# A change to a kernel

A Trainium2 kernel in raw Bass. Each change is traced through the code before it is run; then its result is given, and at the end why.

## The inputs

The reference program's inputs, by name, type and shape:

~~~text
x: float32 [16, 128, 512]
ctx_2048: float32 [16, 128, 512]
mask_BxS2_ik0: int32 [16, 128]
mask_Bx1xSxS2_ff0: float32 [16, 1, 128, 128]
L0_xattn_Wg: float32 [64, 128]
L0_xattn_bg: float32 [64]
L0_xattn_Wtheta: float32 [64, 128]
L0_xattn_btheta: float32 [64]
L0_xattn_Wphi: float32 [64, 128]
L0_xattn_bphi: float32 [64]
L0_xattn_Wz: float32 [128, 64]
L0_xattn_bz: float32 [128]
L0_xattn_gamma: float32 [128]
L0_xattn_beta: float32 [128]
L1_xattn_q_w: float32 [512, 512]
L1_xattn_q_b: float32 [512]
L1_xattn_kv_w: float32 [512, 1024]
L1_xattn_kv_b: float32 [1024]
L1_xattn_out_w: float32 [512, 512]
L1_xattn_out_b: float32 [512]
L1_xattn_postnorm_w: float32 [512]
L1_xattn_mlp_w1: float32 [512, 2048]
L1_xattn_mlp_b1: float32 [2048]
L1_xattn_mlp_w2: float32 [2048, 512]
L1_xattn_mlp_b2: float32 [512]
L2_xattn_ln1_w: float32 [512]
L2_xattn_ln1_b: float32 [512]
L2_xattn_ln2_w: float32 [512]
L2_xattn_ln2_b: float32 [512]
L2_xattn_maa_x: float32 [512]
L2_xattn_maa_w1: float32 [512, 160]
L2_xattn_maa_w2: float32 [5, 32, 512]
L2_xattn_maa_stack: float32 [1, 5, 512]
L2_xattn_time_decay: float32 [512]
L2_xattn_td_w1: float32 [512, 64]
L2_xattn_td_w2: float32 [64, 512]
L2_xattn_u: float32 [32, 16, 1]
L2_xattn_Wr: float32 [512, 512]
L2_xattn_Wk: float32 [512, 512]
L2_xattn_Wv: float32 [512, 512]
L2_xattn_Wg: float32 [512, 512]
L2_xattn_Wo: float32 [512, 512]
L2_xattn_gn_w: float32 [512]
L2_xattn_gn_b: float32 [512]
L2_xattn_ffn_maa_k: float32 [512]
L2_xattn_ffn_maa_r: float32 [512]
L2_xattn_Wfk: float32 [512, 512]
L2_xattn_Wfr: float32 [512, 512]
L2_xattn_Wfv: float32 [512, 512]
L3_xattn_Wq: float32 [512, 512]
L3_xattn_bq: float32 [512]
L3_xattn_Wk: float32 [512, 128]
L3_xattn_bk: float32 [128]
L3_xattn_Wv: float32 [512, 128]
L3_xattn_bv: float32 [128]
L3_xattn_Wo: float32 [512, 512]
L3_xattn_bo: float32 [512]
L3_xattn_gamma: float32 [512]
L3_xattn_beta: float32 [512]
~~~

## The kernel

This version passes the check below. Parts that the changes do not touch are left out, as marked.

~~~python
from contextlib import ExitStack
import concourse.bass as bass
from concourse import mybir
F32 = mybir.dt.float32
F32R = mybir.dt.float32r
I32 = mybir.dt.int32
ALU = mybir.AluOpType
ACT = mybir.ActivationFunctionType
AX = mybir.AxisListType
B = 16
P = 128
D = 512
NC = D // P
# ... lines 14 to 16 left out
H2, D2 = 32, 16
# ... lines 18 to 32 left out
        self.ready, self.free, self.banks, self.per_batch = ready, free, banks, per_batch
# ... lines 34 to 43 left out
        self.bank = self.banks[self.n % len(self.banks)]
# ... lines 45 to 64 left out
        self.ready, self.free, self.bank, self.front, self.loop = ready, free, bank, front, loop
# ... lines 66 to 71 left out
        self.ready, self.free, self.bank = lane.ready, lane.free, lane.bank
        self.claim, self.made, self.read = before + 1, before + 1, before + 2
def layer0(nc, a, PS, sem, C, cols, rows, rows1, ident, hsum, halfs, s_const, s_ident, bn, load_x1, load_ctx1, l0_out,
           weights1, s_w1, ctxT, s_ctx):
    stats, mv, bnt, s_bnv = bn
    with ExitStack() as ctx:
# ... lines 78 to 105 left out
        S = {k: (sem(f"l0_{k}_psum_ready"), sem(f"l0_{k}_psum_free")) for k in rings}
        def ring(k):
            return Ring(*S[k], *rings[k])
        with nc.Block() as block:
            @block.sync
            def _(sp):
# ... lines 112 to 115 left out
                for n in range(2):
                    sp.dma_start(w0[:, n * P:(n + 1) * P].rearrange("p (two o) -> p two o", two=2),
                                 a["w0"][:, n, :].unsqueeze(1).to_broadcast([P, 2, CI])).then_inc(s_w0, 16)
# ... lines 119 to 123 left out
                sp.dma_start(rows[:, :, :], a["rows"].unsqueeze(0).to_broadcast([P, len(ROWS) - ROWS1, D])).then_inc(s_hsum, 16)
                sp.dma_start(rows1[:, :, :], a["rows1"].unsqueeze(0).to_broadcast([P, ROWS1, D])).then_inc(s_hsum, 16)
# ... lines 126 to 392 left out
def layer1(nc, a, PS, sem, C, R, cols_of, ident, halfs, bn_scale, bn_shift, bn, inputs, load_x, load_ctx, loaded, l1_out,
# ... lines 394 to 409 left out
    with ExitStack() as ctx:
# ... lines 411 to 473 left out
        S = {k: (sem(f"l1_{k}_psum_ready"), sem(f"l1_{k}_psum_free")) for k in rings}
# ... lines 475 to 489 left out
        with nc.Block() as block:
# ... lines 491 to 619 left out
            def _(pe):
# ... lines 621 to 625 left out
                def claim(u):
                    pe.wait_ge(u.free, u.claim)
                    return PS[u.bank]
# ... lines 629 to 827 left out
            def _(act):
# ... lines 829 to 839 left out
                def made(u):
                    act.wait_ge(u.ready, u.made)
                    return PS[u.bank]
# ... lines 843 to 852 left out
                def copy_q(i):
                    u = slot(i, "q")
                    ps = made(u)
                    for c in range(NC):
                        ac = nc.scalar.activation(qT[:, c, :], ps[:, c * P:(c + 1) * P], ACT.Identity, bias=C("q_b", c))
                    ac.then_inc(u.free, 1)
                def copy_k(i, half):
                    u = slot(i, f"k{half}")
                    ps = made(u)
                    for e in range(2):
                        c = 2 * half + e
                        ac = nc.scalar.activation(kT[:, c, :], ps[:, e * 256:(e + 1) * 256], ACT.Identity, bias=C("k_b", c))
                    ac.then_inc(u.free, 1)
# ... lines 866 to 869 left out
                def gelu(i, j):
                    u = slot(i + 1, f"h{j}")
                    ps = made(u)
                    for f in range(4):
                        ac = nc.scalar.activation(gT[:, 4 * j + f, :], ps[:, f * P:(f + 1) * P], ACT.Gelu_apprx_tanh,
                                                  bias=C("b1", 4 * j + f))
                    ac.then_inc(u.free, 1)
                def exps(i, g):
                    act.wait_ge(SR.free, SR.read(i, g + 1))
                    for h in pair(g):
                        ac = nc.scalar.activation(probs[:, h, :], probs[:, h, :], ACT.Exp, bias=nmax[:, h:h + 1],
                                                  scale=-1.0, accum_out=rsum[:, h:h + 1])
                    ac.then_inc(s_exp, 1)
# ... lines 883 to 925 left out
                def first_copy(k):
                    act.wait_ge(s_turn0, k + 1)
                    for e in range(2):
                        h = HH + 2 * k + e
                        ac = nc.scalar.activation(probsT[:, :, :, h, :], PS[k][:, 2 * e * P:(2 * e + 2) * P]
                                                  .rearrange("p (n a i) -> p n a i", n=NK, i=D1), ACT.Copy)
                    ac.then_inc(s_copy0, 1)
# ... lines 933 to 952 left out
                for c in range(NC):
                    ac = nc.scalar.activation(xaT2[:, c, 1:P + 1], PS[0][:, c * P:(c + 1) * P], ACT.Identity,
                                              bias=C("ln1_b", c), scale=C("ln1_w", c))
                ac.then_inc(s_xa2, 1)
# ... lines 957 to 959 left out
            def _(dve):
                SR, O = (ring(k) for k in "so")
                dve.wait_ge(s_ones, 1)
                def batch_norm_factors():
# ... lines 964 to 967 left out
                    nc.vector.tensor_scalar(bn_scale[:, :], bnt[:, 1:2], C("bn_gamma"), None, ALU.mult).then_inc(s_bnv, 1)
# ... lines 969 to 986 left out
                def normalise(i, half):
# ... lines 988 to 991 left out
                    for k in range(HH * half, HH * half + HH, 2):
                        nc.vector.tensor_tensor(probs[:, k:k + 2, :], probs[:, k:k + 2, :],
                                                rinv[:, k:k + 2].unsqueeze(2).to_broadcast([P, 2, NK * P]), ALU.mult).then_inc(s_norm, 1)
# ... lines 995 to 1004 left out
                def attention(i):
# ... lines 1006 to 1008 left out
                    nc.vector.tensor_tensor(attnT[:, :, :], PS[b][:, :].rearrange("p (c t) -> p c t", c=NC),
                                            cols_of("v_b").unsqueeze(2).to_broadcast([P, NC, P]), ALU.add).then_inc(O.free, 1)
# ... lines 1011 to 1017 left out
                def rms_norm(i):
                    dve.wait_ge(s_ss, i + 1)
                    nc.vector.tensor_scalar(ms[:, :], ss[:, :], 1.0 / D, 1e-6, ALU.mult, ALU.add).then_inc(s_ms, 1)
                    dve.wait_ge(s_rstd, i + 1)
                    nc.vector.tensor_scalar(an[:, :], ao[:, :], rstd[:, :], None, ALU.mult).then_inc(s_an, 1)
# ... lines 1023 to 1027 left out
                def copy_normed(i):
# ... lines 1029 to 1038 left out
                    nc.vector.tensor_tensor(dst, src, w, ALU.mult).then_inc(s_nT, 1)
                def output(i):
                    u = slot(i + 1, "out")
                    dve.wait_ge(u.ready, u.made)
# ... lines 1043 to 1045 left out
                def first_norm():
# ... lines 1047 to 1053 left out
                    nc.vector.tensor_scalar(nx2[:, :], x2[:, :], mv2[:, 0:1], rstd2[:, :], ALU.subtract, ALU.mult).then_inc(s_nx1, 1)
                def first_shift():
# ... lines 1056 to 1070 left out
                    nc.vector.tensor_scalar(wvm, wvm, 1.0 / D2, None, ALU.mult).then_inc(s_wvm, 1)
# ... lines 1072 to 1127 left out
        self.ready, self.free = bank.ready, bank.free
        self.before = bank.base_free + bank.n_free
        bank.n_free += releases
        bank.n_ready += 1
        self.made = bank.base_ready + bank.n_ready
        self.done = bank.base_free + bank.n_free
        self.bank, self.at, self.psum = bank, bank.n_free, bank.psum
# ... lines 1135 to 1137 left out
        if u.bank not in last or u.at > last[u.bank].at:
# ... lines 1139 to 1142 left out
        self.psum, self.ready, self.free = psum, ready, free
# ... lines 1144 to 1152 left out
def layers23(nc, a, PS, quad, sem, C, R, CS, col_at, ident, hsum, halfs, l1_out, early, s_early, shared, s_w2,
# ... lines 1154 to 1165 left out
    with ExitStack() as ctx:
        def sb(name, shape, dt=F32):
            return ctx.enter_context(nc.sbuf_tensor(name, shape, dt))
        def flat(t):
            return t[:, :, :].rearrange("p c t -> p (c t)")
        def chunked(t):
            return t.rearrange("p (c t) -> p c t", c=NC)
        maa_w1, maa_w2, maa_w2b, td_w1, td_w2 = early
        mlp_w2, gT, latb2, xo = mlp
        W = {"Wg": sb("Wg", [P, NC, D])}
# ... lines 1176 to 1180 left out
        W |= {n: sb(n, [P, NC, D]) for n in ("Wo", "Wfk", "Wfr", "Wfv", "Wq3")}
# ... lines 1182 to 1208 left out
        dev = sb("gn_dev", [P, NC, P])
        sq = sb("gn_squares", [P, NC, P])
        gve = sb("gn_var_eps", [P, H2])
        grs = sb("gn_rstd", [P, H2])
        grr, gated, kk, nx2 = sq, sq, sq, flat(dev)
# ... lines 1214 to 1271 left out
        s_grs = sem("w_gn_rstd_ready")
        s_grr = sem("w_gn_rstd_repeated")
        s_gnorm = sem("w_gn_normed")
        s_gated = sem("w_gated_ready")
# ... lines 1276 to 1289 left out
        s_rinv = sem("a_rinv_ready")
        s_rrep = sem("a_rinv_repeated")
        s_attn = sem("a_attention_ready")
        s_attnT = sem("a_attention_bias_added")
        s_var3 = sem("b_ln_var_ready")
# ... lines 1295 to 1301 stand in the diff
        USES = {("n_xa",): (5, 1), ("p_t5",): (5, 1), ("p_t5t",): (6, 1), ("p_mix",): ("quad", RG), ("p_mix4",): ("quad", 1),
                ("p_u1",): (5, 1), ("p_w",): (7, 1), ("p_k",): (7, 1), ("p_r",): (6, 1), ("p_v",): (6, 1), ("p_g",): (7, 1),
                ("p_level", 0): ("quad", 1), ("p_level", 1): ("quad", 1), ("p_level", 2): ("quad", 1), ("p_level", 3): ("quad", 1),
                ("p_level", 4): ("quad", 1), ("p_level", 5): ("quad", 1), ("p_level", 6): ("quad", 1), ("p_s0",): (7, 1),
                ("w_var",): (7, 1), ("w_rstd",): (6, 1), ("w_out",): (5, 1), ("w_xc",): (5, 1), ("w_fk",): (5, 1), ("w_fr",): (5,
                1), ("w_fv",): (7, 1), ("a_x",): (6, 1), ("a_q",): (5, 1), ("a_kv",): (5, 1), ("a_score", 0): ("quad", RG),
                ("a_score", 1): ("quad", RG), ("a_norm",): (6, 1), ("b_out",): (7, 1)}
        ORDER = dict(
            pe=[("a_x",), ("p_t5",), ("w_var",), ("p_t5t",), ("a_kv",), ("p_mix",), ("b_out",), ("a_q",), ("w_rstd",), ("p_mix4",),
                ("p_k",), ("a_score", 0), ("p_u1",), ("p_r",), ("a_score", 1), ("p_w",), ("w_out",), ("p_level", 0), ("p_v",),
# ... lines 1312 to 1314 left out
            act=[("a_x",), ("p_t5",), ("p_t5t",), ("a_kv",), ("p_xm", 0), ("p_xm", 1), ("p_xm", 2), ("p_xm", 3), ("a_q",),
                 ("b_store",), ("p_xm", 4), ("w_rstd",), ("p_k",), ("a_exp", 1), ("p_u1",), ("a_exp", 2), ("p_r",), ("p_w",),
                 ("a_exp", 0), ("a_exp", 3), ("a_exp", 5), ("a_exp", 4), ("w_xc",), ("p_v",), ("a_exp", 7), ("p_g",), ("a_exp", 6),
                 ("w_fk",), ("w_fr",), ("a_norm",), ("n_xa",), ("p_level6",), ("a_bias",), ("p_wkv",)],
            dve=[("w_var",), ("p_s0c",), ("n_ln1",), ("p_xm", 0), ("b_out",), ("p_xm", 3), ("b_ln",), ("p_xm", 1), ("w_rstd",),
                 ("p_xm", 2), ("a_max", 3), ("a_max", 1), ("a_max", 2), ("a_max", 0), ("p_xm", 4), ("w_gate",), ("a_max", 5),
                 ("a_max", 7), ("a_max", 6), ("a_max", 4), ("p_rup", 0), ("w_out",), ("a_turn", 0), ("p_merge", 0), ("a_turn", 1),
# ... lines 1322 to 1330 left out
        HEAD = dict(
            pe=[(0, "p_t5"), (0, "p_t5t"), (0, "p_mix"), (15, "m_out", 1), (0, "p_r"), (0, "p_u1"), (0, "p_mix4"), (0, "p_k"), (0,
# ... lines 1333 to 1335 left out
                "p_mix4"), (1, "p_r"), (1, "p_w"), (2, "n_xa"), (0, "w_rstd"), (1, "p_level", 0), (1, "p_v"), (1, "p_level", 1), (0,
                "w_out"), (1, "p_level", 2), (1, "p_g"), (1, "p_level", 3), (0, "w_xc"), (2, "p_t5"), (1, "p_level", 4), (0,
                "a_kv"), (2, "p_t5t"), (1, "p_level", 5), (0, "w_fk"), (1, "p_level", 6), (0, "w_fr"), (2, "p_mix"), (0, "w_fv"),
                (1, "p_s0"), (1, "p_av"), (0, "a_x"), (2, "p_mix4"), (1, "p_av6"), (0, "a_q"), (1, "w_var"), (2, "p_u1"), (0,
                "a_score", 0), (2, "p_r"), (2, "p_w"), (1, "w_rstd"), (0, "a_score", 1), (2, "p_k"), (1, "w_out"), (3, "n_xa"), (2,
# ... lines 1341 to 1437 left out
        TAIL_BANK = {(13, ("a_x",)): 6, (15, ("p_t5",)): 5, (14, ("w_var",)): 7, (15, ("p_t5t",)): 5, (13, ("a_kv",)): 6, (12,
                     ("b_out",)): 7, (13, ("a_q",)): 5, (14, ("w_rstd",)): 6, (15, ("p_k",)): 7, (15, ("p_u1",)): 7, (15, ("p_r",)):
                     5, (15, ("p_w",)): 6, (14, ("w_out",)): 6, (15, ("p_v",)): 5, (14, ("w_xc",)): 7, (15, ("p_g",)): 6, (14,
                     ("w_fk",)): 7, (14, ("w_fr",)): 7, (14, ("w_fv",)): 7, (13, ("a_norm",)): 6, (15, ("p_s0",)): 7, (14,
                     ("a_x",)): 7, (15, ("w_var",)): 5, (14, ("a_kv",)): 5, (13, ("b_out",)): 7, (14, ("a_q",)): 6, (15,
                     ("w_rstd",)): 7, (15, ("w_out",)): 6, (15, ("w_xc",)): 6, (15, ("w_fk",)): 5, (15, ("w_fr",)): 6, (15,
# ... lines 1444 to 1450 left out
        def steps(eng, name_of, segments):
# ... lines 1452 to 1454 left out
            def step(*index):
                index = dict(zip(stages, index))
                uses = {}
                for key in ORDER["pe"]:
                    if key in USES and index[key[0][0]] is not None:
                        bank, releases = USES[key]
                        uses[key] = Use(banks[bank], releases)
# ... lines 1462 to 1465 left out
            for b, *key in HEAD["pe"]:
                key = tuple(key)
                if key in USES:
                    bank, releases = USES[key]
                    early[b + stages.index(key[0][0])][key] = Use(banks[HEAD_BANK.get((b, key), bank)], releases)
# ... lines 1471 to 1480 left out
            step(*(B - 1 - k for k in range(last + 1)))
            late = {i: {} for i in range(B, B + last)}
            for b, *key in TAIL["pe"]:
                key = tuple(key)
# ... lines 1485 to 1490 stand in the diff
                segments[name](b, late[b + stages.index(name[0])], *args)
        def products(lv):
            if lv == 0:
                return flat(w0)
# ... lines 1495 to 1501 left out
        def last_probs(k):
            t = AD[:, 8 * (k % RG):8 * (k % RG) + 8, :].rearrange("p n t -> p (n t)") if k < RG else flat(xmix[:, k - RG, :, :])
# ... lines 1504 to 1508 left out
        with nc.Block() as block:
            @block.sync
            def _(sp):
# ... lines 1512 to 1530 left out
                def w_lda(i, uses):
                    if later(i):
                        u = uses[("a_score", 1)]
                        sp.wait_ge(u.free, u.done)
                    sp.dma_start(ctxT[:, :, :], a["ctxT"][i]).then_inc(s_inA, 16)
                    sp.dma_start(mask[:, :], a["mask3"][i]).then_inc(s_inA, 16)
                def p_v(i, uses):
# ... lines 1538 to 1543 left out
                    sp.wait_ge(u.free, u.done)
# ... lines 1545 to 1566 left out
                def x_wld(i, uses):
                    sp.wait_ge(s_stored1, 16 * (B + 1))
                    for h in range(HC):
                        sp.dma_start(W["Wo"][D2 * h:D2 * (h + 1), :, :], a["Wo"][h:P:HC, :, :]).then_inc(s_w3, 16)
                    for n in ("Wfk", "Wfr", "Wfv"):
                        sp.dma_start(W[n][:, :, :], a[n]).then_inc(s_w3, 16)
# ... lines 1573 to 1575 left out
                    sp.dma_start(W["Wo3"][:, :, :], a["Wo3"]).then_inc(s_w4, 16)
# ... lines 1577 to 1579 left out
            def _(pool):
# ... lines 1581 to 1583 left out
                def x_wg(i, uses):
                    for c in range(NC):
                        nc.gpsimd.tensor_copy(W["Wg"][:, c, :].rearrange("p (m h j) -> p m h j", m=NC, j=D2),
                                              wgraw[:, c, :].rearrange("p (m j h) -> p m h j", m=NC, j=D2)).then_inc(s_wg, 1)
                def power(dst, src, n=1):
                    return nc.gpsimd.tensor_tensor(dst, src, halfs[:, 0:n], ALU.pow)
# ... lines 1590 to 1595 left out
                def n_rstd(i, uses):
                    pool.wait_ge(s_var1, i + 1)
                    power(rstd[:, :], ve[:, :]).then_inc(s_rstd1, 1)
# ... lines 1599 to 1602 left out
                def p_s0b(i, uses):
# ... lines 1604 to 1606 left out
                    nc.gpsimd.tensor_tensor(s0b[:, :, :, :], s0[:, :, :].unsqueeze(2).to_broadcast([P, NC, HC, D2]),
                                            hsum[:, :].unsqueeze(1).unsqueeze(3).to_broadcast([P, NC, HC, D2]), ALU.mult)\
                        .then_inc(s_s0b, 1)
                def p_wl(i, uses):
# ... lines 1611 to 1613 left out
                    src, at, n = flat(w0), 0, D
                    for lv in range(1, LV):
# ... lines 1616 to 1620 left out
                        nc.gpsimd.tensor_tensor(dst, pairs[:, :, 0], pairs[:, :, 1], ALU.mult).then_inc(s_wl, 1)
                        src, at = dst, at + n
                def p_ur(i, uses):
                    u = uses[("p_r",)]
                    pool.wait_ge(u.free, u.done)
# ... lines 1626 to 1628 left out
                    nc.gpsimd.tensor_tensor(rm[:, :, :].rearrange("p c (n two) -> p c n two", two=2),
                                            rT[:, :, :].rearrange("p c (n two) -> p c n two", two=2),
                                            ue[:, :, :].unsqueeze(2).to_broadcast([P, NC, HALF, 2]), ALU.mult).then_inc(s_ur, 1)
                def p_k0(i, uses):
                    u = uses[("p_k",)]
                    pool.wait_ge(u.free, u.done)
                    odd = [t[:, :, :, :].rearrange("p c (n two) e -> p c n (two e)", two=2)[:, :, :, 2:4] for t in (K0, K2)]
                    nc.gpsimd.tensor_tensor(odd[0], odd[1], CS("u").unsqueeze(2).unsqueeze(3).to_broadcast([P, NC, HALF, 2]), ALU.mult)\
                        .then_inc(s_k0, 1)
                def p_kup(i, uses, lv):
                    if lv:
                        u = uses[("p_level", lv)]
                        pool.wait_ge(u.ready, u.made)
                    else:
                        u = uses[("p_k",)]
                        pool.wait_ge(u.free, u.done)
                        pool.wait_ge(s_wl, (LV - 1) * (i + 1))
                    n = 1 << lv
                    k, ks = [t[:, :, :, :].rearrange("p c t e -> p (c t e)").rearrange("p (n two w) -> p n two w", two=2, w=2 * n)[:, :, 0, :]
                             for t in (K2, K0 if lv == 0 else K2)]
                    w = products(lv).rearrange("p (n two) -> p n two", two=2)[:, :, 1]
                    nc.gpsimd.tensor_tensor(k, ks, w.unsqueeze(2).to_broadcast([P, D // (2 * n), 2 * n]), ALU.mult)\
                        .then_inc(s_kup, 1)
# ... lines 1652 to 1663 stand in the diff
                        pool.wait_ge(s_sx2, i)
                    pool.sem_inc(s_hold, 1)
                    nc.gpsimd.tensor_copy(xcT[:, :, 0], row0[:, :]).then_inc(s_first2, 1)
                def w_rstd2(i, uses):
                    pool.wait_ge(s_var2, i + 1)
                    power(rstdb[:, :], veb[:, :]).then_inc(s_rstd2, 1)
# ... lines 1670 to 1674 left out
                def a_norm(i, uses):
# ... lines 1676 to 1681 left out
                    nc.gpsimd.tensor_copy(rrep.rearrange("p (c g d) -> p c g d", c=G3, d=D3),
                                          rinv[:, :, :].rearrange("p g c -> p c g").unsqueeze(3)
                                          .to_broadcast([P, G3, KV3, D3])).then_inc(s_rrep, 1)
                def b_rstd(i, uses):
                    pool.wait_ge(s_var3, i + 1)
                    power(lrstd[:, :], lve[:, :]).then_inc(s_rstd3, 1)
                steps(pool, "pool", dict(x_zero=x_zero, x_wg=x_wg, n_first=n_first, n_rstd=n_rstd, p_xm=p_xm, p_s0b=p_s0b, p_wl=p_wl, p_ur=p_ur, p_k0=p_k0, p_kup=p_kup,
                                         w_pow=w_pow, w_rep=w_rep, w_first=w_first, w_rstd2=w_rstd2, a_x3b=a_x3b, a_norm=a_norm,
                                         b_rstd=b_rstd))
            @block.tensor
            def _(pe):
                def m_out(i, uses, j):
# ... lines 1694 to 1700 stand in the diff
                def turn4(u, b, src):
                    claim(u)
                    for c in range(NC):
                        mm = nc.tensor.transpose(PS[b][:, c * P:(c + 1) * P], src[:, c * P:(c + 1) * P], ident[:, :])
                    mm.then_inc(u.ready, 1)
                def channel_major(u, b, w, xT):
                    claim(u)
# ... lines 1708 to 1711 left out
                def token_major(u, b, w, xT):
                    claim(u)
# ... lines 1714 to 1722 left out
                def n_xa(i, uses):
                    pe.wait_ge(s_nx1, i + 1)
                    turn4(uses[("n_xa",)], uses[("n_xa",)].psum, nx)
                def p_t5(i, uses):
                    u, b = uses[("p_t5",)], uses[("p_t5",)].psum
                    if isinstance(i, int) and i == 0:
                        pe.wait_ge(s_early, 16 * 8)
                    claim(u)
# ... lines 1731 to 1734 left out
                def p_t5t(i, uses):
                    u, b = uses[("p_t5t",)], uses[("p_t5t",)].psum
                    claim(u)
# ... lines 1738 to 1741 left out
                def p_mix(i, uses):
                    u, t = uses[("p_mix",)], uses[("p_t5t",)]
                    claim(u)
                    pe.wait_ge(t.free, t.done)
# ... lines 1746 to 1751 left out
                def p_mix4(i, uses):
                    u, t = uses[("p_mix4",)], uses[("p_t5t",)]
                    claim(u)
                    pe.wait_ge(t.free, t.done)
# ... lines 1756 to 1766 left out
                def p_w(i, uses):
                    u, b, t = uses[("p_w",)], uses[("p_w",)].psum, uses[("p_u1",)]
                    claim(u)
                    pe.wait_ge(t.free, t.done)
# ... lines 1771 to 1793 left out
                def p_level(i, uses, lv):
# ... lines 1795 to 1803 left out
                    for c in range(NC):
# ... lines 1805 to 1821 left out
                        if lv == 6:
                            for r in range(RG):
                                rr = slice(SB * r, SB * r + SB)
# ... lines 1825 to 1829 left out
                def p_s0(i, uses):
                    u, b = uses[("p_s0",)], uses[("p_s0",)].psum
                    claim(u)
# ... lines 1833 to 1837 left out
                def p_av(i, uses):
                    b, t = uses[("p_s0",)].psum, uses[("p_level", 5)]
                    pe.wait_ge(s_v2, 64 * i + 64)
                    pe.wait_ge(t.free, t.done)
# ... lines 1842 to 1848 left out
                def p_av6(i, uses):
                    u, b, t = uses[("p_s0",)], uses[("p_s0",)].psum, uses[("p_level", 6)]
                    pe.wait_ge(t.free, t.done)
# ... lines 1852 to 1856 left out
                def w_var(i, uses):
                    u, b = uses[("w_var",)], uses[("w_var",)].psum
                    claim(u)
                    pe.wait_ge(s_sq, i + 1)
                    for c in range(NC):
                        mm = nc.tensor.matmul(PS[b][:, HC * c:HC * (c + 1)], sq[:, c, :], hsum[:, :], start=True, stop=True)
                    mm.then_inc(u.ready, 1)
                def w_rstd(i, uses):
                    u, b = uses[("w_rstd",)], uses[("w_rstd",)].psum
# ... lines 1866 to 1877 stand in the diff
                    turn4(uses[("w_xc",)], uses[("w_xc",)].psum, nx2)
                def w_fk(i, uses):
                    pe.wait_ge(s_xk2, i + 1)
                    channel_major(uses[("w_fk",)], uses[("w_fk",)].psum, columns(W["Wfk"]), rows(xk2))
                def w_fr(i, uses):
                    pe.wait_ge(s_xr2, i + 1)
                    token_major(uses[("w_fr",)], uses[("w_fr",)].psum, W["Wfr"], rows(xr2))
                def w_fv(i, uses):
                    pe.wait_ge(s_kk, i + 1)
                    token_major(uses[("w_fv",)], uses[("w_fv",)].psum, W["Wfv"], rows(kk))
                def a_x(i, uses):
                    pe.wait_ge(s_x3, i + 1)
                    turn4(uses[("a_x",)], uses[("a_x",)].psum, x3)
                def a_q(i, uses):
# ... lines 1892 to 1894 left out
                    pe.wait_ge(t.free, t.done)
                    channel_major(uses[("a_q",)], uses[("a_q",)].psum, columns(W["Wq3"]), rows(x3T))
                def a_kv(i, uses):
                    u, b = uses[("a_kv",)], uses[("a_kv",)].psum
                    if isinstance(i, int) and i == 0:
                        pe.wait_ge(s_w4, 16 * 4)
                    claim(u)
# ... lines 1902 to 1907 left out
                def a_score(i, uses, half):
                    u = uses[("a_score", half)]
                    claim(u)
                    if half == 0:
                        for t in latest([uses[("a_q",)], uses[("a_kv",)]]):
                            pe.wait_ge(t.free, t.done)
                    for c in range(2):
                        for r in range(RG):
                            rr = slice(SB * r, SB * r + SB)
# ... lines 1917 to 1926 left out
                def a_value(i, uses, half):
# ... lines 1928 to 1933 left out
                    else:
                        for t in latest([uses[("a_turn", RG * half + r)] for r in range(RG)]):
                            pe.wait_ge(t.free, t.done)
# ... lines 1937 to 1947 left out
                steps(pe, "pe", dict(m_out=m_out, n_xa=n_xa, p_t5=p_t5, p_t5t=p_t5t, p_mix=p_mix, p_mix4=p_mix4, p_u1=p_u1, p_w=p_w, p_k=p_k, p_r=p_r, p_v=p_v,
                                     p_g=p_g, p_level=p_level, p_s0=p_s0, p_av=p_av, p_av6=p_av6, w_var=w_var,
                                     w_rstd=w_rstd, w_out=w_out, w_xc=w_xc, w_fk=w_fk, w_fr=w_fr, w_fv=w_fv, a_x=a_x, a_q=a_q,
                                     a_kv=a_kv, a_score=a_score, a_turn=a_turn, a_value=a_value, a_norm=a_norm, b_out=b_out))
            @block.scalar
            def _(act):
# ... lines 1954 to 1956 left out
                def made(u, b):
                    act.wait_ge(u.ready, u.made)
                    return PS[b]
# ... lines 1960 to 1962 left out
                def scaled(dst, ps, w, b, u):
                    for c in range(NC):
                        ac = nc.scalar.activation(dst[:, c, 1:P + 1], ps[:, c * P:(c + 1) * P], ACT.Identity,
                                                  bias=C(b, c), scale=C(w, c))
                    ac.then_inc(u.free, 1)
# ... lines 1968 to 1972 left out
                def p_t5(i, uses):
                    u, ps = use(uses, "p_t5")
                    nc.scalar.activation(t5[:, 0:P], ps[:, 0:P], ACT.Tanh)
                    nc.scalar.activation(t5[:, P:2 * P].rearrange("p (m d) -> p m d", m=NC),
                                         ps[:, P:P + DM].unsqueeze(1).to_broadcast([P, NC, DM]), ACT.Tanh).then_inc(u.free, 1)
                    act.wait_ge(u.free, u.done)
# ... lines 1979 to 1982 left out
                def p_xm(i, uses, f):
                    u = uses[("p_mix",)] if f < NM - 1 else uses[("p_mix4",)]
                    act.wait_ge(u.ready, u.made)
                    for c in range(NC):
                        ps = PS[f][:, c * P:(c + 1) * P] if f < NM - 1 else PS[c][:, 0:P]
                        ac = nc.scalar.activation(xmix[:, f, c, :], ps, ACT.Identity, bias=C("maa_stack", f * NC + c))
                    ac.then_inc(u.free, 1)
# ... lines 1990 to 1994 left out
                def p_w(i, uses):
                    u, ps = use(uses, "p_w")
                    for c in range(NC):
                        ac = nc.scalar.activation(w0[:, c, :], ps[:, c * P:(c + 1) * P], ACT.Exp, bias=C("decay", c))
                    ac.then_inc(u.free, 1)
                    act.wait_ge(u.free, u.done)
                    nc.scalar.activation(w0[:, :, :], w0[:, :, :], ACT.Exp, scale=-1.0).then_inc(s_w, 1)
                def p_k(i, uses):
# ... lines 2003 to 2005 left out
                    for e in range(2):
                        for odd, dst in enumerate((K0, K2)):
                            ac = nc.scalar.activation(dst[:, :, :, e].rearrange("p c (n two) -> p c n two", two=2)[:, :, :, odd],
                                                      ps[:, :].rearrange("p (c n two) -> p c n two", c=NC, two=2)[:, :, :, odd],
                                                      ACT.Copy, scale=emask[:, e:e + 1])
                    ac.then_inc(u.free, 1)
                def p_r(i, uses):
                    u, ps = use(uses, "p_r")
                    nc.scalar.activation(rT[:, :, :], chunked(ps[:, :]), ACT.Copy).then_inc(u.free, 1)
                def p_v(i, uses):
                    u, ps = use(uses, "p_v")
                    nc.scalar.activation(v[:, :, :, :], ps[:, :].rearrange("p (c j h) -> p c h j", c=NC, j=D2), ACT.Copy)\
                        .then_inc(u.free, 1)
                def p_g(i, uses):
                    u, ps = use(uses, "p_g")
                    if later(i):
                        act.wait_ge(s_gated, i)
                    nc.scalar.activation(g[:, :, :], chunked(ps[:, :]), ACT.Tanh, scale=0.5).then_inc(s_tanh, 1)
                def p_level6(i, uses):
                    u = uses[("p_level", 6)]
                    act.wait_ge(u.ready, u.made)
                    nc.scalar.activation(AD6[:, :, :].rearrange("p (r n) t -> p r (n t)", r=RG), quad[:, 0:RG, 0:256],
                                         ACT.Copy).then_inc(u.free, 1)
                def p_wkv(i, uses):
                    u = uses[("p_s0",)]
                    act.wait_ge(u.ready, u.made)
                    if later(i):
                        t = uses[("w_fv",)]
                        act.wait_ge(t.ready, t.made)
                    ps = chunked(PS[uses[("p_s0",)].psum][:, :])
                    nc.scalar.activation(sq[:, :, :], ps, ACT.Square).then_inc(s_sq, 1)
                    nc.scalar.activation(dev[:, :, :], ps, ACT.Copy).then_inc(u.free, 1)
                    act.wait_ge(u.free, u.done)
# ... lines 2039 to 2048 stand in the diff
                def w_xc(i, uses):
                    u, ps = use(uses, "w_xc")
                    scaled(xcT, ps, "ln2_w", "ln2_b", u)
                def w_fk(i, uses):
                    u, ps = use(uses, "w_fk")
                    nc.scalar.activation(kk[:, :, :], chunked(ps[:, :]), ACT.Relu).then_inc(u.free, 1)
                    act.wait_ge(u.free, u.done)
# ... lines 2056 to 2060 left out
                def a_x(i, uses):
                    u, ps = use(uses, "a_x")
                    nc.scalar.activation(x3T[:, :, :], chunked(ps[:, :]), ACT.Copy).then_inc(u.free, 1)
                def a_q(i, uses):
                    u, ps = use(uses, "a_q")
                    for c in range(G3):
                        ac = nc.scalar.activation(qT[:, c, :], ps[:, c * P:(c + 1) * P], ACT.Identity, bias=bq[:, c:c + 1],
                                                  scale=D3 ** -0.5)
                    ac.then_inc(u.free, 1)
# ... lines 2070 to 2079 left out
                def a_exp(i, uses, k):
# ... lines 2081 to 2083 left out
                    for c in range(2):
                        for e in range(2):
# ... lines 2086 to 2088 left out
                            ac = nc.scalar.activation(s, s, ACT.Exp, bias=nmax[:, k, 2 * c + e:2 * c + e + 1], scale=-1.0,
                                                      accum_out=rsum[:, kv, gr:gr + 1])
                    ac.then_inc(s_exp, 1)
                def a_norm(i, uses):
                    u, ps = use(uses, "a_norm")
                    nc.scalar.activation(attn, chunked(ps[:, :]), ACT.Copy).then_inc(u.free, 1)
                def a_bias(i, uses):
                    if later(i):
                        u = uses[("b_out",)]
                        act.wait_ge(u.ready, u.made)
# ... lines 2099 to 2103 left out
                steps(act, "act", dict(m_store=m_store, n_xa=n_xa, p_t5=p_t5, p_t5t=p_t5t, p_xm=p_xm, p_u1=p_u1, p_w=p_w, p_k=p_k, p_r=p_r, p_v=p_v, p_g=p_g,
                                       p_level6=p_level6, p_wkv=p_wkv, w_rstd=w_rstd, w_xc=w_xc, w_fk=w_fk, w_fr=w_fr,
# ... lines 2106 to 2109 left out
            def _(dve):
                E = dict(n=Steps(3), w=Steps(2), b=Steps(3))
                dve.sem_inc(s_store, 16)
                n_setup = 0
                def made_constant(op):
                    nonlocal n_setup
# ... lines 2116 to 2122 stand in the diff
                    made_constant(nc.vector.tensor_scalar(bq[:, :], CS("bq3"), D3 ** -0.5, None, ALU.mult))
                    made_constant(nc.vector.tensor_reduce(emask[:, :], hsum[:, :].rearrange("p (h e) -> p e h", e=2), AX.X, ALU.add))
                    made_constant(nc.vector.tensor_reduce(eye[:, :], ident[:, :].rearrange("p (t e) -> p t e", e=2), AX.X, ALU.add))
                    dve.wait_ge(s_setup, n_setup)
                    made_constant(nc.vector.tensor_scalar(bk3e[:, :], emask[:, :], C("bk3"), None, ALU.mult))
# ... lines 2128 to 2144 left out
                def made(u):
                    dve.wait_ge(u.ready, u.made)
                def use(uses, name):
                    u = uses[(name,)]
                    made(u)
                    return u, PS[u.psum]
# ... lines 2151 to 2161 left out
                def n_nx(i, uses):
                    dve.wait_ge(s_rstd1, i + 1)
                    nc.vector.tensor_scalar(nx[:, :], x[:, :], mv[:, 0:1], rstd[:, :], ALU.subtract, ALU.mult)\
                        .then_inc(s_nx1, 1)
                def n_shift(i, uses):
                    u = uses[("n_xa",)]
                    dve.wait_ge(u.free, u.done)
# ... lines 2169 to 2179 left out
                def p_xm(i, uses, f):
# ... lines 2181 to 2183 left out
                    else:
                        u = uses[("p_mix4",)]
                        dve.wait_ge(u.free, u.done)
                    nc.vector.tensor_tensor(xmix[:, f, :, :], xmix[:, f, :, :], sx[:, :, :], ALU.mult).then_inc(s_mixed, 1)
                def p_gate(i, uses):
                    u, ps = use(uses, "p_g")
                    dve.wait_ge(s_tanh, i + 1)
                    nc.vector.scalar_tensor_tensor(out=flat(g), in0=flat(g), scalar=1.0, in1=ps[:, :],
                                                   op0=ALU.add, op1=ALU.mult).then_inc(u.free, 1)
                grid = quad[:, 0:RG, :].rearrange("p r (n t) -> p (r n) t", t=HALF)
                def p_rup(i, uses, lv):
                    if lv:
                        made(uses[("p_level", lv)])
# ... lines 2197 to 2203 left out
                    odd = flat(rT).rearrange("p (n two w) -> p n two w", two=2, w=n)[:, :, 1, :]
                    nc.vector.tensor_tensor(odd, odd, w.unsqueeze(2).to_broadcast([P, D // (2 * n), n]), ALU.mult).then_inc(s_rup, 1)
                def p_merge(i, uses, lv):
                    u = uses[("p_level", lv)]
                    made(u)
                    if lv:
                        t = uses[("p_level", lv - 1)]
                        dve.wait_ge(t.free, t.done)
# ... lines 2212 to 2217 left out
                    if lv == 0:
                        op = nc.vector.copy_predicated(AD[:, :, :], lm[:, NLM:NLM + HALF].unsqueeze(1).to_broadcast([P, RG * NC * 2, HALF]),
                                                       grid)
                    elif lv < 5:
                        op = nc.vector.copy_predicated(
                            AD[:, :, :].rearrange("p q (n two w) -> p q n two w", two=2, w=n)[:, :, :, 1, :],
                            lm[:, at:at + m].unsqueeze(1).unsqueeze(3).to_broadcast([P, RG * NC * 2, m, n]),
# ... lines 2225 to 2228 left out
                def p_s0c(i, uses):
                    dve.wait_ge(s_s0, 16 * i + 16)
                    nc.vector.tensor_reduce(s0m[:, :], s0[:, :, :], AX.X, ALU.add).then_inc(s_s0m, 1)
                    dve.wait_ge(s_s0m, i + 1)
                    nc.vector.scalar_tensor_tensor(out=s0[:, :, :], in0=s0m[:, :].unsqueeze(2).to_broadcast([P, NC, D2]),
                                                   scalar=-1.0 / D2, in1=s0[:, :, :], op0=ALU.mult, op1=ALU.add).then_inc(s_s0c, 1)
                def w_var(i, uses):
# ... lines 2236 to 2241 stand in the diff
                    if i == B - 1:
# ... lines 2243 to 2248 stand in the diff
                    E["w"].begin(i)
                    u, ps = use(uses, "w_out")
                    dve.wait_ge(s_xres, 32 * i + 32)
                    nc.vector.tensor_tensor(x1[:, :], ps[:, :], xres[:, :], ALU.add).then_inc(u.free, 1)
                    dve.wait_ge(u.free, u.done)
                    layer_norm_stats(x1[:, :], st6b, mvb, veb, 1e-5, E["w"], s_dveW, s_var2)
                    E["w"].end()
                def w_ln2(i, uses):
                    dve.wait_ge(s_rstd2, i + 1)
                    nc.vector.tensor_scalar(nx2, x1[:, :], mvb[:, 0:1], rstdb[:, :], ALU.subtract, ALU.mult)\
                        .then_inc(s_nx2, 1)
                def w_sx(i, uses):
                    u = uses[("w_xc",)]
                    dve.wait_ge(u.free, u.done)
                    dve.wait_ge(s_first2, i + 1)
                    nc.vector.tensor_tensor(sx2[:, :, :], xcT[:, :, 0:P], xcT[:, :, 1:P + 1], ALU.subtract).then_inc(s_sx2, 1)
                def ffn_in(dst, name):
                    for c in range(NC):
                        op = nc.vector.scalar_tensor_tensor(out=dst[:, c, :], in0=sx2[:, c, :], scalar=C(name, c),
                                                            in1=xcT[:, c, 1:P + 1], op0=ALU.mult, op1=ALU.add)
                    return op
                def w_xk(i, uses):
                    dve.wait_ge(s_sx2, i + 1)
                    if later(i):
                        u = uses[("a_q",)]
                        dve.wait_ge(u.ready, u.made)
                    ffn_in(xk2, "ffn_k").then_inc(s_xk2, 1)
                def w_xr(i, uses):
                    dve.wait_ge(s_sx2, i + 1)
                    if later(i):
                        u = uses[("a_score", 1)]
                        dve.wait_ge(u.ready, u.made)
                    ffn_in(xr2, "ffn_r").then_inc(s_xr2, 1)
                def w_fv(i, uses):
                    u, ps = use(uses, "w_fv")
                    t = uses[("w_fr",)]
                    dve.wait_ge(t.free, t.done)
                    nc.vector.scalar_tensor_tensor(out=sig, in0=sig, scalar=1.0, in1=ps[:, :],
                                                   op0=ALU.add, op1=ALU.mult).then_inc(u.free, 1)
                    dve.wait_ge(u.free, u.done)
                    if later(i):
                        dve.wait_ge(s_x3b, i)
                    nc.vector.scalar_tensor_tensor(out=x3[:, :], in0=sig, scalar=0.5, in1=x1[:, :],
                                                   op0=ALU.mult, op1=ALU.add).then_inc(s_x3, 1)
# ... lines 2293 to 2320 left out
                def a_copy(i, uses, k):
# ... lines 2322 to 2325 left out
                    nc.vector.tensor_copy(last_probsT(k), PS[u.psum][:, :]).then_inc(u.free, 1)
# ... lines 2327 to 2329 left out
                def a_norm(i, uses):
                    u = uses[("a_norm",)]
                    dve.wait_ge(s_av, 2 * (i + 1))
                    dve.wait_ge(u.free, u.done)
                    if i == B - 1:
                        nc.vector.tensor_tensor(attn, chunked(PS[OAV][:, :]), attn, ALU.mult).then_inc(s_attn, 1)
# ... lines 2336 to 2341 left out
                def b_out(i, uses):
# ... lines 2343 to 2346 left out
                    dve.wait_ge(u.free, u.done)
                    layer_norm_stats(y, lst6, lmv, lve, 1e-6, E["b"], s_dveA, s_var3)
                def b_ln(i, uses):
                    dve.wait_ge(s_rstd3, i + 1)
                    dve.wait_ge(s_store, 16 * i + 16)
                    nc.vector.scalar_tensor_tensor(out=out[:, :], in0=y, scalar=lmv[:, 0:1], in1=R("gamma3"),
                                                   op0=ALU.subtract, op1=ALU.mult).then_inc(s_dveA, E["b"].tick())
                    dve.wait_ge(s_dveA, E["b"].now)
                    nc.vector.scalar_tensor_tensor(out=out[:, :], in0=out[:, :], scalar=lrstd[:, :], in1=R("beta3"),
                                                   op0=ALU.mult, op1=ALU.add).then_inc(s_out, 1)
# ... lines 2357 to 2361 left out
def program(nc, a):
    ctx = ExitStack()
    with ctx:
        def sb(name, shape, dt=F32):
            return ctx.enter_context(nc.sbuf_tensor(name, shape, dt))
        def sem(name):
            return ctx.enter_context(nc.semaphore(name))
        quad = ctx.enter_context(nc.psum_tensor("quad", [P, 4, 512], F32))
        PS = [quad[:, k, :] for k in range(4)]
# ... lines 2371 to 2450 left out
        def load_ctx1(sp, i):
            sp.dma_start(maski[:, :], a["mask1"][i].unsqueeze(0).to_broadcast([P, P])).then_inc(s_mask, 16)
# ... lines 2453 to 2542 left out
~~~

## The check

Each version is built for the chip and then run in the instruction-level simulator with its race detector on. The run must end, and the outputs must be finite and agree with the reference within bounds. A version can fail by a data race, a semaphore race, a deadlock, NaN or inf, wrong values, a read of memory that it has not written, or a refusal by the build. The simulator fills memory that was never written with NaN and refuses most reads of bytes that still belong to an earlier tile.

## Change 1, to the kernel above

~~~diff
--- before.py
+++ after.py
@@ -1295,7 +1295,7 @@
         s_rstd3 = sem("b_ln_rstd_ready")
         s_out = sem("b_out_ready")
         s_store = sem("out_stored")
-        s_mlp = sem("l1_last_output_ready")
+        s_last = sem("l1_last_output_then_half_of_last_rstd_ready")
         s_mlpx = sem("l1_last_output_added")
         OAV = 4
         S = {k: (sem(f"l23_{k}_psum_ready"), sem(f"l23_{k}_psum_free")) for k in ("quad", 5, 6, 7)}
@@ -1485,6 +1485,8 @@
                 i = b + stages.index(key[0][0])
                 if key in USES or key[0] == "a_turn":
                     bank, releases = USES.get(key, (0, 1))
+                    if (b, *key) == (B - 1, "w_rstd"):
+                        releases = 2
                     late[i][key] = Use(banks[TAIL_BANK.get((b, key), bank)], releases)
             late[B + 1]["p_g",] = late[B]["p_g",]
             for b, name, *args in TAIL[name_of]:
@@ -1652,12 +1654,24 @@
                 def w_pow(i, uses):
                     u = uses[("w_var",)]
                     pool.wait_ge(u.free, u.done)
+                    if i == B - 1:
+                        power(grs[:, 0:H2 // 2], gve[:, 0:H2 // 2], H2 // 2).then_inc(s_grs, 1)
+                        pool.wait_ge(s_grs, B)
+                        repeat_rstd(0, H2 // 2)
+                        power(grs[:, H2 // 2:H2], gve[:, H2 // 2:H2], H2 // 2).then_inc(s_grs, 1)
+                        return
                     power(grs[:, :], gve[:, :], H2).then_inc(s_grs, 1)
+                def repeat_rstd(h0, h1):
+                    nc.gpsimd.tensor_copy(flat(grr)[:, D2 * h0:D2 * h1].rearrange("p (h j) -> p h j", j=D2),
+                                          grs[:, h0:h1].unsqueeze(2).to_broadcast([P, h1 - h0, D2])).then_inc(s_grr, 1)
                 def w_rep(i, uses):
+                    if i == B - 1:
+                        pool.wait_ge(s_grs, B + 1)
+                        repeat_rstd(H2 // 2, H2)
+                        return
                     pool.wait_ge(s_grs, i + 1)
                     pool.sem_inc(s_hold, 1)
-                    nc.gpsimd.tensor_copy(flat(grr).rearrange("p (h j) -> p h j", j=D2), grs[:, :].unsqueeze(2).to_broadcast([P, H2, D2]))\
-                        .then_inc(s_grr, 1)
+                    repeat_rstd(0, H2)
                 def w_first(i, uses):
                     pool.wait_ge(s_xres, 32 * i + 32)
                     if later(i):
@@ -1694,7 +1708,7 @@
                     for f in range(4 * j, 4 * j + 4):
                         mm = nc.tensor.matmul(PS[OAV][:, :], gT[:, f, :], mlp_w2[:, f, :], start=False, stop=(f == 15))
                     if j == 3:
-                        mm.then_inc(s_mlp, 1)
+                        mm.then_inc(s_last, 1)
                 def claim(u):
                     if not isinstance(u.before, int) or u.before > 0:
                         pe.wait_ge(u.free, u.before)
@@ -1866,12 +1880,24 @@
                     claim(u)
                     pe.wait_ge(s_grr, i + 1)
                     for c in range(NC):
+                        if i == B - 1 and c == NC // 2:
+                            mm.then_inc(s_last, 1)
+                            pe.wait_ge(s_grr, B + 1)
                         mm = nc.tensor.transpose(PS[b][:, c * P:(c + 1) * P], flat(grr)[:, c * P:(c + 1) * P], ident[:, :])
                     mm.then_inc(u.ready, 1)
                 def w_out(i, uses):
                     if isinstance(i, int) and i == 0:
                         pe.wait_ge(s_w3, 16 * (HC + 3))
                     pe.wait_ge(s_gated, i + 1)
+                    if i == B - 1:
+                        u = uses[("w_out",)]
+                        claim(u)
+                        for c in range(NC):
+                            if c == NC // 2:
+                                pe.wait_ge(s_gated, B + 1)
+                            mm = nc.tensor.matmul(PS[u.psum][:, :], gated[:, c, :], W["Wo"][:, c, :], start=(c == 0), stop=(c == NC - 1))
+                        mm.then_inc(u.ready, 1)
+                        return
                     token_major(uses[("w_out",)], uses[("w_out",)].psum, W["Wo"], rows(gated))
                 def w_xc(i, uses):
                     pe.wait_ge(s_nx2, i + 1)
@@ -2039,10 +2065,16 @@
                     act.sem_inc(s_ogc, 1)
                 def w_rstd(i, uses):
                     u = uses[("w_rstd",)]
-                    act.wait_ge(u.free, u.done)
+                    if i == B - 1:
+                        act.wait_ge(u.free, u.done - 1)
+                    else:
+                        act.wait_ge(u.free, u.done)
                     if isinstance(i, int) and i == 0:
                         act.wait_ge(s_gn, 16 * 2 * HC)
                     for c in range(NC):
+                        if i == B - 1 and c == NC // 2:
+                            ac.then_inc(s_gnorm, 1)
+                            act.wait_ge(u.free, u.done)
                         ac = nc.scalar.activation(dev[:, c, :], dev[:, c, :], ACT.Identity, bias=gn[:, NC + c:NC + c + 1],
                                                   scale=gn[:, c:c + 1])
                     ac.then_inc(s_gnorm, 1)
@@ -2116,7 +2148,7 @@
                     n_setup += 1
                     op.then_inc(s_setup, 1)
                 def m_add(i, uses):
-                    dve.wait_ge(s_mlp, 1)
+                    dve.wait_ge(s_last, 1)
                     dve.wait_ge(s_stored1, 16 * i + 16)
                     nc.vector.tensor_tensor(xo[:, :], PS[OAV][:, :], latb2[:, :], ALU.add).then_inc(s_mlpx, 1)
                 def x_setup(i, uses):
@@ -2236,6 +2268,14 @@
                     u, ps = use(uses, "w_var")
                     nc.vector.tensor_scalar(gve[:, :], ps[:, 0:H2], 1.0 / D2, 1e-5, ALU.mult, ALU.add).then_inc(u.free, 1)
                 def w_rstd(i, uses):
+                    if i == B - 1:
+                        u, h = uses[("w_rstd",)], NC // 2
+                        ps = chunked(PS[u.psum][:, :])
+                        dve.wait_ge(s_last, 2)
+                        nc.vector.tensor_tensor(dev[:, 0:h, :], dev[:, 0:h, :], ps[:, 0:h, :], ALU.mult).then_inc(u.free, 1)
+                        made(u)
+                        nc.vector.tensor_tensor(dev[:, h:, :], dev[:, h:, :], ps[:, h:, :], ALU.mult).then_inc(u.free, 1)
+                        return
                     u, ps = use(uses, "w_rstd")
                     nc.vector.tensor_tensor(dev[:, :, :], dev[:, :, :], chunked(ps[:, :]), ALU.mult).then_inc(u.free, 1)
                 def w_gate(i, uses):
@@ -2243,6 +2283,14 @@
                         u = uses[("p_g",)]
                         dve.wait_ge(u.free, u.done)
                     dve.wait_ge(s_gnorm, i + 1)
+                    if i == B - 1:
+                        for k in range(2):
+                            c = slice(NC // 2 * k, NC // 2 * k + NC // 2)
+                            if k:
+                                dve.wait_ge(s_gnorm, B + 1)
+                            nc.vector.scalar_tensor_tensor(out=gated[:, c, :], in0=dev[:, c, :], scalar=0.5, in1=g[:, c, :],
+                                                           op0=ALU.mult, op1=ALU.mult).then_inc(s_gated, 1)
+                        return
                     nc.vector.scalar_tensor_tensor(out=gated[:, :, :], in0=dev[:, :, :], scalar=0.5, in1=g[:, :, :],
                                                    op0=ALU.mult, op1=ALU.mult).then_inc(s_gated, 1)
                 def w_out(i, uses):
~~~

### Trace

1. Hunks in order.
- `s_mlp` is renamed `s_last`, one semaphore for two events.
- TAIL `Use` of `(B-1, "w_rstd")` gets `releases = 2`; its bank is 7 by `TAIL_BANK` `(15, ("w_rstd",)): 7`.
- Pool: `w_pow` and `w_rep` split `grs` and `grr` into halves for batch 15; `repeat_rstd` is new; the last `w_rep` no longer increments `s_hold`.
- PE: `m_out` increments `s_last`; `w_rstd` increments it after transpose c=1 and then waits `s_grr` B+1; `w_out` waits `s_gated` B+1 before c=2.
- ACT: `w_rstd` waits `u.done - 1`, then `u.done`, with two `s_gnorm` increments.
- DVE: `m_add` uses `s_last`; `w_rstd` and `w_gate` split into halves of `dev`, `gated` and bank 7.

2. Do the half shapes agree? H2=32, D2=16, so `repeat_rstd(0, 16)` covers columns 0:256 and `repeat_rstd(16, 32)` covers 256:512 of `flat(grr)`. Sources are [P,16,16] broadcasts, matching. `power` with n=16 reads `halfs[:, 0:16]`. All operands are SBUF, legal for GpSimd. `repeat_rstd` is defined after `w_pow`, yet `steps(pool, ...)` runs after both definitions. `mm` and `ac` are bound when c=2 is met. Shapes and names close.

3. Pool counts. Before batch 15, `s_grs` is 15. The first half-power makes 16 and `pool.wait_ge(s_grs, B)` sees it before the copy; the second power makes 17 and `w_rep` waits `B + 1`. Each partition's bytes stay with one core and the waits cover visibility in any case. `s_grr` goes 15, 16, 17, from Pool alone. PE waits 16 and then 17, each needing its own copy.

4. Is the earlier write of `grr`, an alias of `sq`, safe inside `w_pow`? PE reads `sq` in `w_var`, DVE evacuates that bank after `u.ready`, and Pool has waited `u.free, u.done` for it. The reads of `sq` precede the copy through that chain.

5. Can `s_last` be met by the wrong increment? `m_out` with j==3 gives the first increment, and it belongs to layer 1's last batch, shown at the start of HEAD as `(15, "m_out", 1)`. `w_rstd` of batch 15 gives the second, in TAIL. Both are attached to PE matmul-class instructions, and the Trainium skill page on TensorE says matmuls complete in program order. `m_add` needs 1, DVE `w_rstd` needs 2. The exact line of `(15, "m_out", 3)` is left out, but no printed line puts it late. No ambiguity is shown.

6. Bank 7 free count. Let `u.before` = F. PE claims at F, `u.done` = F+2. DVE increments to F+1 after the first multiply and F+2 after the second. ACT waits F+1 for `dev` c=0,1 and F+2 for c=2,3. Later uses begin from `bank.n_free += releases`, so they start at F+2. The counts agree.

7. `s_gnorm`: ACT makes 16 after c=1 and 17 after c=3. DVE `w_gate` waits 16, multiplies c=0,1, then waits 17. `s_gated` becomes 16 and 17; PE `w_out` waits 16, accumulates c=0,1, and waits 17 before c=2. `start=(c == 0), stop=(c == NC - 1)` is one group. This closes as counting.

8. `gated` also aliases `sq`, so does writing `gated[:, 0:2, :]` overwrite a live `grr`? Its columns 0:256 were read by transposes 0 and 1, complete when DVE passed `s_last` 2. Pool's second copy and PE's second transposes touch columns 256:512. The second `gated` half follows ACT's c=3, hence `u.done`, hence DVE's `made(u)`, hence PE's final transpose. Both halves are ordered.

9. Deadlock? Chain: Pool half 0, PE c=0,1, DVE half 0, ACT half 0; Pool half 1, PE c=2,3, DVE half 1, ACT half 1, then `w_gate`, then `w_out`. No printed wait points backwards. The missing last `s_hold` increment matters only if something counts on it; any such wait is in left-out lines, and none is printed. No cycle follows from printed code.

10. Bank 7 during the split. PE runs transposes c=0,1 into `PS[b][:, 0:256]`, increments `s_last`, then only does `pe.wait_ge(s_grr, B + 1)` before transposes c=2,3 into `PS[b][:, 256:512]`. DVE, after `dve.wait_ge(s_last, 2)`, reads `ps[:, 0:h, :]`, the first 1 KiB of the same 2 KiB bank on all 128 partitions. Does anything hold PE's c=2 until that DVE read ends? `s_grr` B+1 comes from Pool's `repeat_rstd(H2 // 2, H2)`, which waits only on `s_grs` B+1, itself from Pool's second `power`. Neither depends on DVE's first multiply. DVE's `u.free` increment is awaited by ACT, not by PE before c=2. In the other direction, DVE's read waits only for c=0,1. So the read and the second pair of writes are unordered.

11. Do disjoint columns save it? The bytes do not overlap: 0:256 against 256:512. Yet the Trainium skill's page on PSUM says a TensorE write and a VectorE read in the same bank and 32-partition quadrant collide even at disjoint columns, with no arbitration, and that guarding must go by bank. Both instructions span all four quadrants of bank 7. If Pool's second copy lands while DVE is reading, the two are simultaneous. Pool's time for a 16-column power and a 256-column copy may keep them apart, but that is only timing. In the old code DVE waited `u.ready`, after all four transposes, so this overlap is new.

12. Remaining neighbours: ACT writes `dev[:, 0:2, :]` while DVE's second multiply touches `dev[:, 2:, :]`, SBUF and disjoint, so it is harmless. `w_out` reads `gated[:, 0:2]` while DVE writes `gated[:, 2:4]`, also disjoint SBUF.

13. Weighing: counts, aliases and shapes hold, and values should be right in any order that avoids the collision. The one unclosed place is bank 7, where DVE's half-read and PE's later transposes have no ordering edge. The forecast is that the race detector reports it as a PSUM bank conflict; the residual doubt is whether the detector judges by byte range, or by actual overlap in time, in which case it would pass.

Verdict before the run: it fails with a data race (chance of passing: 33 in 100).

### Result

The version failed with a data race.

~~~text
PsumBankConflict: PSUM bank conflict (core 0): DVE READ(bank7) and the earlier PE WRITE(bank7) both use PSUM bank 7, partitions 0-31, and nothing orders them: the earlier instruction is PE instruction #11004 and engine DVE is only synchronized with PE instructions through #11002.
Prior Instruction I-14021 :  PE Matmult out=[dt.float32@bank7_set+384:[[512, 128], [1, 128]]] in=[dt.float32@ident_set:[[128, 128], [1, 128]], dt.float32@gn_squares_set+384:[[512, 128], [1, 128]]] start_tensor_calc=True stop_tensor_calc=True is_transpose=True tile_size=(128, 128) tile_position=(0, 0)  update:S[l23_7_psum_ready]++1
Current Instruction I-19833 : DVE TensorTensor wait:S[l1_last_output_then_half_of_last_rstd_ready]>=2 out=[dt.float32@gn_dev_set:[[512, 128], [1, 256]]] in=[dt.float32@gn_dev_set:[[512, 128], [1, 256]], dt.float32@bank7_set:[[512, 128], [1, 256]]] op=AluOpType.mult  update:S[l23_7_psum_free]++1
~~~

## Trying a fix

Step 10 found this fault, and step 11 the bank rule. I-14021, PE #11004, is the c=3 transpose into `bank7_set+384`; I-19833 is DVE's half-read after `s_last` 2. A repair must hold PE's c=2 until that read releases bank 7, at `u.done - 1`.

~~~diff
--- before.py
+++ after.py
@@ -1884,4 +1884,5 @@
                             mm.then_inc(s_last, 1)
                             pe.wait_ge(s_grr, B + 1)
+                            pe.wait_ge(u.free, u.done - 1)
                         mm = nc.tensor.transpose(PS[b][:, c * P:(c + 1) * P], flat(grr)[:, c * P:(c + 1) * P], ident[:, :])
                     mm.then_inc(u.ready, 1)
~~~

With F = `u.before`, PE now waits for F+1, which only the first multiply brings, so bank 7 alternates between PE and DVE. F+2 follows `made(u)`, hence PE's new wait, so no count races. The new risk is a deadlock if a left-out TAIL order puts a DVE step before `w_rstd` that needs a PE step after it; ORDER makes that unlikely, since both engines run `w_rstd` ahead of the scores and maxima. The dropped `s_hold` increment remains a smaller doubt. Chance of passing: 82 in 100.

The patched version passed the check.

The run confirms that the wait closes the conflict and brings no deadlock in the left-out TAIL order; the patched version was not run on a chip. The patch cures the fault. It gives up the overlap of DVE's first multiply with the last two transposes. The cause's "A repair must hold PE's c=2" is too strong: a separate bank for the second half, or DVE's old wait for `u.ready` before its first read, would also close the conflict. The forecast guessed at TAIL from `ORDER`. No printed line shows another place to mend.

## Why change 1 failed

The deciding rule, in the message and in the Trainium skill's PSUM page, is that two engines may not use one bank and quadrant at once, even at disjoint columns. Before the change DVE waited `u.ready`, which comes after all four transposes. That page says the chip raises an error and the reader mostly gets wrong data, so a run on a chip would go wrong whenever the accesses overlap in time; no chip run is shown.

The trace in hindsight. The forecast before the first run was right, and steps 10 and 11 decided it; both hold. The recounted values hold too: `s_grs` and `s_grr` reach 16 and 17, `s_gnorm` and `s_gated` 16 and 17, `u.free` F+1 and F+2. Step 5 (the place of the j == 3 `m_out`) and step 9 (waits on `s_hold`) rested on left-out lines, and said so. The result settles step 13's doubt: the checker judges by bank and missing order, not byte range. The patched version still splits the work and skips the last `s_hold` increment, so those doubts are settled for the simulator too.

To carry over. When a change lets one engine start using a PSUM bank before another has finished with the rest of it, check that the other engine's next access to the same bank and quadrant is ordered against that use, since accesses at disjoint columns of one bank and quadrant can still collide.
